# A change to a kernel

A Trainium2 kernel in raw Bass. Each change is traced through the code before it is run; then its result is given, and at the end why.

## The inputs

The reference program's inputs, by name, type and shape:

~~~text
x: float32 [8, 256, 256]
ctx_1024: float32 [8, 120, 256]
mask_BxS2_bf0: bool [8, 120]
mask_BxS2_bk1: bool [8, 120]
L0_attn_Wq: float32 [256, 256]
L0_attn_bq: float32 [256]
L0_attn_Wk: float32 [256, 256]
L0_attn_bk: float32 [256]
L0_attn_Wv: float32 [256, 256]
L0_attn_bv: float32 [256]
L0_attn_Wo: float32 [256, 256]
L0_attn_bo: float32 [256]
L0_xattn_U_w: float32 [256, 256]
L0_xattn_D_param: float32 [1, 256]
L0_ffn_U1: float32 [256, 64]
L0_ffn_V1: float32 [64, 1024]
L0_ffn_b1: float32 [1024]
L0_ffn_U2: float32 [1024, 64]
L0_ffn_V2: float32 [64, 256]
L0_ffn_b2: float32 [256]
~~~

## The kernel

This version passes the check below. Parts that the changes do not touch are left out, as marked.

~~~python
from contextlib import ExitStack
import numpy as np
import concourse.bass as bass
from concourse import mybir
ALU = mybir.AluOpType
ACT = mybir.ActivationFunctionType
AX = mybir.AxisListType
F32 = mybir.dt.float32
F32R = mybir.dt.float32r
BF16 = mybir.dt.bfloat16
U8 = mybir.dt.uint8
P = 128
EPS = 1e-5
MASKED = -3.0e38
Q_PARTS = (0, 0, 0, 1, 1, 2)
K_PARTS = (0, 1, 2, 0, 1, 0)
class Batch:
    def __init__(self, b, parity, turn):
        self.b, self.parity, self.turn = b, parity, turn
def batch_at(pair, k):
    return Batch(2 * pair + k, k % 2, pair + k // 2)
def decoder_layer(nc, io):
    B, S, D = io["x"].shape
    SC = io["ctx"].shape[1]
    NT, NC = S // P, D // P
    H, DH = 16, D // 16
    HC = H // NC
    HG = 4
    NG = H // HG
    W = 32
    F = io["b1"].shape[0] * io["b1"].shape[1]
    NF = F // P
    R = io["u1"].shape[-1]
    NP = len(Q_PARTS)
    KR = NP * DH
    KM = KR + 3
    SCALE = float(DH) ** -0.5
    FT = 2 * NT
    FN = FT * P
    LOADS = {"u1": 2, "v1": 2, "attention": 3, "ffn": 5}
    assert S == 2 * P and D == 2 * P and R == 64 and H % HG == 0 and B % 2 == 0
    ctx = ExitStack()
    with ctx:
        def sb(name, shape, dt=F32):
            return ctx.enter_context(nc.sbuf_tensor(name, shape, dt))
        def sem(name):
            return ctx.enter_context(nc.semaphore(name))
# ... lines 48 to 61 left out
        minus_half, eps_sb = sb("minus_half", [P, FT]), sb("eps", [P, FT])
        xres = sb("xres", [P, B, NT, D])
        cbuf = [sb(f"cbuf{i}", [SC, D]) for i in range(2)]
        stats = [sb(f"stats{i}", [P, FT, 6]) for i in range(3)]
# ... lines 66 to 73 left out
        kp = [sb(f"kp{i}", [P, 3, NC, S], BF16) for i in range(2)]
        qs = [sb(f"qs{i}", [P, H, S], BF16) for i in range(2)]
        ks = [sb(f"ks{i}", [P, H, S], BF16) for i in range(2)]
        vsb = [sb(f"v{i}", [P, NT, H, W]) for i in range(2)]
        smax = sb("smax", [P, NT, H])
        smax_r = sb("smax_r", [P, NT, H])
        smax_p = sb("smax_p", [P, NT, 5, H], BF16)
# ... lines 81 to 101 left out
        bank = [ctx.enter_context(nc.psum_tensor(f"bank{i}", [P, 512], F32)) for i in range(8)]
        def chunks(t):
            return bank[t][:, :].rearrange("p (c n) -> p c n", c=2)
        w_in = {n: sem(n + "_loaded") for n in (*weights, "bq", "bk", "bv", "attention", "ffn")}
        x_in, c_in = [sem(f"x_loaded{i}") for i in range(3)], [sem(f"ctx_loaded{i}") for i in range(2)]
        v_zero = sem("buffers_zeroed")
        ident_ok, const_ok, w_high, w_low = sem("ident_ok"), sem("const_ok"), sem("w_high"), sem("w_low")
# ... lines 109 to 114 left out
        v_ok = sem("v_ready")
        stacked = [[sem(f"stacked{i}_heads{j}") for j in range(2)] for i in range(2)]
        mstacked = [sem(f"max_stacked{i}") for i in range(2)]
        max_ps, max_read = sem("max_scores_in_psum"), sem("max_scores_read")
        msplit, mparts, mT_ps, mT_ok = sem("max_split_step"), sem("max_parts"), sem("maxT_in_psum"), sem("maxT_ready")
        sc_ps, exp_done, av_done, av_evac = sem("scores_in_psum"), sem("probs_ready"), sem("av_group_done"), sem("av_copied")
        att_ps, att_rc, att_ok = sem("att_in_psum"), sem("att_reciprocal"), sem("att_normed")
        attT_ps, attT_h, attT_l = sem("attT_in_psum"), sem("attT_high"), sem("attT_low")
        bo_added, proj_ps, x1_ok = sem("bo_added"), sem("proj_in_psum"), sem("x1_ready")
        x1T_ps, x1T_h, x1T_l = sem("x1T_in_psum"), sem("x1T_high"), sem("x1T_low")
        cT_ps, cT_ok, uq_ps, uq_ok, up_ps, up_ok = (sem(n) for n in ("cT_in_psum", "cT_ready", "uq_in_psum", "uq_ready", "up_in_psum", "up_ready"))
        mask_ok = sem("mask_ok")
        xs_ps, xs_max, xs_neg, xs_exp, xs_rec = (sem(n) for n in ("xs_in_psum", "xs_masked", "xs_negmax", "xs_exp", "xs_reciprocal"))
        xpT_ps, xpT_ok, pv_ps, x2_ok = (sem(n) for n in ("xpT_in_psum", "xpT_ready", "pv_in_psum", "x2_ready"))
        x2T_ps, x2T_h, x2T_l = sem("x2T_in_psum"), sem("x2T_high"), sem("x2T_low")
        low_ps, low_h, low_ok = sem("low_in_psum"), sem("low_high"), sem("low_ready")
        hid_ps, gel_ok, gel_used, r2_ok = (sem(n) for n in ("hidden_in_psum", "gelu_ready", "gelu_used", "rank2_ready"))
        out_ps, b2_added, y_ok, stored = sem("ffn_in_psum"), sem("b2_added"), sem("y_ready"), sem("stored")
        def wait(eng, s, n):
            if not (isinstance(n, int) and n <= 0):
                eng.wait_ge(s, n)
        PAIRS = B // 2
        block = ctx.enter_context(nc.Block())
        def steps(eng, between, heads, last):
            def at(b):
                return [batch_at(0, b + d) if 0 <= b + d < B else None for d in range(4)]
            for b in range(-3, 0):
                between(*at(b))
                heads(*at(b))
            whole = (B - 3) // 2
            with eng.Fori(0, whole) as pair:
                for k in range(2):
                    now = [batch_at(pair, k + d) for d in range(4)]
                    between(*now)
                    heads(*now)
            for b in range(2 * whole, B - 1):
                between(*at(b))
                heads(*at(b))
            between(*at(B - 1))
            last(at(B - 1)[0])
        @block.sync
        def _(sp):
            sp.dma_start(xres[:, 0:1], io["x"][0:1].rearrange("b (t p) d -> p b t d", p=P)).then_inc(x_in[0], 16)
            for n in ("wq", "wk", "wv"):
                sp.dma_start(weights[n][0][:], io[n].rearrange("(c p) n -> p c n", p=P)).then_inc(w_in[n], 16)
            sp.dma_start(xres[:, 1:2], io["x"][1:2].rearrange("b (t p) d -> p b t d", p=P)).then_inc(x_in[1], 16)
            for n in ("uw", "wo"):
                sp.dma_start(weights[n][0][:], io[n].rearrange("(c p) n -> p c n", p=P)).then_inc(w_in[n], 16)
            sp.dma_start(xres[:, 2:B], io["x"][2:B].rearrange("b (t p) d -> p b t d", p=P)).then_inc(x_in[2], 16)
            for half in range(2):
                sp.dma_start(weights["u1"][0][:, :, half * R:(half + 1) * R], io["u1"].rearrange("(c p) n -> p c n", p=P)).then_inc(w_in["u1"], 16)
                sp.dma_start(weights["v1"][0][half * R:(half + 1) * R, :], io["v1"]).then_inc(w_in["v1"], 16)
                sp.dma_start(v2[half * R:(half + 1) * R, :], io["v2"]).then_inc(w_in["ffn"], 16)
            sp.dma_start(u2[:], io["u2"].rearrange("(f p) n -> p f n", p=P)).then_inc(w_in["ffn"], 16)
            sp.dma_start(b1[:], io["b1"]).then_inc(w_in["ffn"], 16)
            sp.dma_start(b2[:], io["b2"].partition_broadcast(P)).then_inc(w_in["ffn"], 16)
            cuts = (("k", 0, part_h), ("q", 0, part_h), ("q", 1, part_m), ("q", 2, part_l), ("k", 1, part_m), ("k", 2, part_l))
            stacks = {"q": (qp, Q_PARTS, qs), "k": (kp, K_PARTS, ks)}
            def stack(e, half):
                for n, level, done in cuts:
                    parts, which, dst = stacks[n]
                    if half == 0:
                        sp.wait_ge(done[n], e.b + 1)
                    for row in (i for i, w in enumerate(which) if w == level):
                        sp.dma_start(
                            dst[e.parity][row * DH:(row + 1) * DH, half * H // 2:(half + 1) * H // 2].rearrange("r (h c) s -> r h (c s)", c=NC),
                            parts[e.parity][half * P // 2:(half + 1) * P // 2, level].rearrange("p c s -> p (c s)")).then_inc(stacked[e.parity][half], 16)
            def heads(post, late, mid, early):
                if early:
                    stack(early, 0)
                if post and mid:
                    sp.wait_ge(pv_ps, post.b + 1)
                    sp.dma_start(cbuf[mid.parity][:], io["ctx"][mid.b]).then_inc(c_in[mid.parity], 16)
            def between(post, late, mid, early):
                if mid:
                    if post:
                        sp.wait_ge(sc_ps, H * (post.b + 1))
                    stack(mid, 1)
            steps(sp, between, heads, lambda post: None)
            def store(b):
                sp.wait_ge(y_ok, b + 1)
                sp.dma_start(io["out"][bass.ds(b, 1)].rearrange("b (t p) d -> p b t d", p=P), xres[:, bass.ds(b, 1)]).then_inc(stored, 16)
            with sp.Fori(0, B) as b:
                store(b)
            sp.wait_ge(stored, 16 * B)
        @block.gpsimd
        def _(pool):
            pool.memset(ident[:], 0.0).then_inc(ident_ok, 1)
            pool.memset(ident_bf[:], 0.0).then_inc(ident_ok, 1)
            pool.memset(minus_half[:], -0.5).then_inc(const_ok, 1)
            pool.memset(eps_sb[:], EPS).then_inc(const_ok, 1)
            pool.wait_ge(ident_ok, 2)
            for m in (ident, ident_bf):
                pool.affine_select(out=m[:], in_=m[:], compare_op=ALU.not_equal, fill=1.0, base=0,
                                   pattern=[[-1, P]], channel_multiplier=1).then_inc(ident_ok, 1)
            pool.wait_ge(const_ok, 2)
            pool.wait_ge(ident_ok, 4)
            def rstd_of(ln, n, tiles):
                pool.wait_ge(ln_mv[ln], n + 1)
                pool.tensor_tensor(var_eps[ln][:, 0:tiles], mv[ln][:, 0:tiles, 1], eps_sb[:, 0:tiles], ALU.add).then_inc(ln_var[ln], 1)
                pool.wait_ge(ln_var[ln], n + 1)
                pool.tensor_tensor(rstd[ln][:, 0:tiles], var_eps[ln][:, 0:tiles], minus_half[:, 0:tiles], ALU.pow).then_inc(ln_rstd[ln], 1)
            def cut(n, whole, rest, parts, e, low_part):
                if not low_part:
                    pool.wait_ge(full[n], e.b + 1)
                    pool.wait_ge(part_h[n], e.b + 1)
                    pool.tensor_tensor(rest[:], whole[:], parts[e.parity][:, 0], ALU.subtract).then_inc(rest1[n], 1)
                else:
                    pool.wait_ge(part_m[n], e.b + 1)
                    pool.tensor_tensor(parts[e.parity][:, 2], rest[:], parts[e.parity][:, 1], ALU.subtract).then_inc(part_l[n], 1)
            def heads(post, late, mid, early):
                if post:
                    rstd_of(1, post.b, NT)
                if late:
                    if isinstance(late.b, int) and late.b == 0:
                        pool.wait_ge(w_in["attention"], 16 * LOADS["attention"])
                    pool.wait_ge(ln_done[0], late.b + 1)
                    pool.tensor_tensor(xres[:, late.b], xres[:, late.b], bo[:, None, :].to_broadcast([P, NT, D]), ALU.add).then_inc(bo_added, 1)
                if early:
                    cut("q", qf, qr, qp, early, False)
                    cut("q", qf, qr, qp, early, True)
                    cut("k", kf, kr, kp, early, False)
                    cut("k", kf, kr, kp, early, True)
                if late and not mid:
                    for i in range(2):
                        rstd_of(2, i, FT)
            def between(post, late, mid, early):
                if early:
                    rstd_of(0, early.b, NT)
            def ffn(i, post, more):
                if post:
                    rstd_of(1, post.b, NT)
                elif more:
                    rstd_of(2, i + 1, FT)
                pool.wait_ge(ln_done[2], i + 1)
                pair = xres[:, bass.ds(2 * i, 2)].rearrange("p b t d -> p (b t) d")
                pool.tensor_tensor(pair, pair, b2[:, None, :].to_broadcast([P, FT, D]), ALU.add).then_inc(b2_added, 1)
            def ffn_first(post):
                pool.wait_ge(w_in["ffn"], 16 * LOADS["ffn"])
                ffn(0, post, True)
            steps(pool, between, heads, ffn_first)
            with pool.Fori(1, PAIRS - 1) as i:
                ffn(i, None, True)
            ffn(PAIRS - 1, None, False)
        @block.vector
        def _(dve):
            def fill_buffers():
                for i in range(2):
                    dve.memset(vsb[i][:], 0.0).then_inc(v_zero, 1)
                dve.memset(smax_p[:], 0.0).then_inc(v_zero, 1)
                dve.wait_ge(v_zero, 3)
                for i in range(2):
                    dve.memset(vsb[i][:, :, :, DH:DH + 1], 1.0).then_inc(v_zero, 1)
            def weight_low(n, order=tuple(weights)):
                whole, high, lo = weights[n]
                dve.wait_ge(w_high, order.index(n) + 1)
                dve.tensor_tensor(lo[:], whole[:], high[:].bitcast(F32), ALU.subtract).then_inc(w_low, 1)
            def norm_stats(ln, n, x, tiles):
                for t in range(tiles):
                    last = dve.bn_stats(stats[ln][:, t], x[:, t])
                last.then_inc(ln_stats[ln], 1)
                dve.wait_ge(ln_stats[ln], n + 1)
                dve.memset(wait_pad[:], 0.0)
                for t in range(tiles):
                    last = dve.bn_aggr(mv[ln][:, t], stats[ln][:, t])
                last.then_inc(ln_mv[ln], 1)
            def norm_apply(ln, n, x, y, tiles):
                dve.wait_ge(ln_rstd[ln], n + 1)
                for t in range(tiles):
                    last = dve.tensor_scalar(y[:, t], x[:, t], mv[ln][:, t, 0:1], rstd[ln][:, t:t + 1], ALU.subtract, ALU.mult)
                last.then_inc(ln_done[ln], 1)
            def low_part(ps, parts, high_ok, lo_ok, n):
                dve.wait_ge(high_ok, n + 1)
                dve.tensor_tensor(parts[1][:], ps, parts[0][:].bitcast(F32), ALU.subtract).then_inc(lo_ok, 1)
            def maximum(mid, h):
                dve.wait_ge(max_ps, H * mid.b + h + 1)
                dve.tensor_reduce(smax[:, :, h], chunks(h % 2), AX.X, ALU.max).then_inc(max_read, 1)
            def post_uq(p):
                dve.wait_ge(uq_ps, p.b + 1)
                for c in range(NC):
                    last = dve.tensor_scalar(uqT[:, c], bank[7][:, 256 + c * SC:256 + (c + 1) * SC], 0.0, dpar[:, c:c + 1], ALU.max, ALU.mult)
                last.then_inc(uq_ok, 1)
            def post_mask(p, scores):
                dve.wait_ge(xs_ps, p.b + 1)
                dve.tensor_scalar(neg_mask[:], mask_u8[:, p.b], MASKED, None, ALU.mult).then_inc(mask_ok, 1)
                dve.wait_ge(mask_ok, p.b + 1)
                dve.memset(wait_pad[:], 0.0)
                for t in range(NT):
                    last = dve.tensor_tensor_reduce(xsc[:, t], bank[scores][:, t * SC:(t + 1) * SC], neg_mask[:], 1.0, MASKED,
                                                    ALU.add, ALU.max, xmax[:, t:t + 1])
                last.then_inc(xs_max, 1)
                dve.wait_ge(xs_max, p.b + 1)
                dve.tensor_scalar(xneg[:], xmax[:], 4.0, -0.25, ALU.mult, ALU.mult).then_inc(xs_neg, 1)
            def post_sum(p):
                dve.wait_ge(xs_exp, p.b + 1)
                dve.reciprocal(xrec[:], xsum[:]).then_inc(xs_rec, 1)
            def post_add(p, values):
                dve.wait_ge(xs_rec, p.b + 1)
                dve.wait_ge(pv_ps, p.b + 1)
                for t in range(NT):
                    last = dve.scalar_tensor_tensor(out=xres[:, p.b, t], in0=bank[values][:, t * D:(t + 1) * D], scalar=xrec[:, t:t + 1],
                                                    in1=x1[:, t], op0=ALU.mult, op1=ALU.add)
                last.then_inc(x2_ok, 1)
            def heads(post, late, mid, early):
                for h in range(H):
                    if mid and 1 <= h < H - 1:
                        maximum(mid, h + 1)
                    if early and isinstance(early.b, int) and early.b == 0:
                        for n in {2: ("wk", "wv"), 5: ("uw", "wo"), 7: ("u1", "v1")}.get(h, ()):
                            weight_low(n)
                        if h == 8:
                            for i in range(2):
                                dve.memset(ks[i][KR:P], 1.0).then_inc(const_ok, 1)
                    if post:
                        if h == 0:
                            norm_stats(1, post.b, x1, NT)
                        if h == 1:
                            norm_apply(1, post.b, x1, x1n, NT)
                        if h == 4:
                            low_part(chunks(6), x1T, x1T_h, x1T_l, post.b)
                        if h == 9:
                            post_mask(post, 6)
                        if h == 12:
                            post_sum(post)
                        if h == 14:
                            post_add(post, 7)
                    if late and not mid:
                        if h == 2:
                            ffn_stats(0)
                        if h == 3:
                            ffn_norm(0)
                        if h == 6:
                            ffn_turned(0, (0, 1))
                        if h == 7:
                            ffn_stats(1)
                        if h == 8:
                            ffn_norm(1)
                        if h == 14:
                            ffn_low(0)
            def between(post, late, mid, early):
                if early:
                    if isinstance(early.b, int) and early.b <= 2:
                        dve.wait_ge(x_in[early.b], 16)
                    norm_stats(0, early.b, xres[:, early.b], NT)
                    if isinstance(early.b, int) and early.b == 0:
                        fill_buffers()
                if late:
                    dve.wait_ge(max_read, H * (late.b + 1))
                    dve.tensor_scalar(smax_p[:, :, 0], smax[:], -1.0, None, ALU.mult).then_inc(msplit, 1)
                    dve.wait_ge(msplit, 3 * late.b + 1)
                    dve.scalar_tensor_tensor(out=smax_r[:], in0=smax[:], scalar=-1.0, in1=smax_p[:, :, 0], op0=ALU.mult, op1=ALU.subtract).then_inc(msplit, 1)
                    dve.wait_ge(msplit, 3 * late.b + 2)
                    dve.tensor_copy(smax_p[:, :, 1], smax_r[:]).then_inc(msplit, 1)
                    dve.wait_ge(msplit, 3 * late.b + 3)
                    dve.tensor_tensor(smax_p[:, :, 2], smax_r[:], smax_p[:, :, 1], ALU.subtract).then_inc(mparts, 1)
                if mid:
                    if isinstance(mid.b, int) and mid.b == 0:
                        dve.wait_ge(w_in["bv"], 16)
                    dve.wait_ge(qkv_ps["v"], mid.b + 1)
                    dve.tensor_tensor(vsb[mid.parity][:, :, :, 0:DH], bank[6][:, :].rearrange("p (t h w) -> p t h w", t=NT, w=DH),
                                      bv[:, None, :].to_broadcast([P, NT, D]).rearrange("p t (h w) -> p t h w", w=DH), ALU.add).then_inc(v_ok, 1)
                if post:
                    n = post.b
                    if isinstance(n, int) and n == 0:
                        dve.wait_ge(w_in["attention"], 16 * LOADS["attention"])
                    dve.wait_ge(cT_ps, n + 1)
                    dve.tensor_copy(cT[:], bank[7][:, 0:NC * SC].rearrange("p (c n) -> p c n", c=NC)).then_inc(cT_ok, 1)
                if early:
                    wait(dve, xT_ps, early.b)
                    norm_apply(0, early.b, xres[:, early.b], xn, NT)
                    if isinstance(early.b, int) and early.b == 0:
                        weight_low("wq")
                if post:
                    for t in range(NT):
                        rows = bank[2 + t][:, :].rearrange("p (h w) -> p h w", w=W)
                        dve.wait_ge(att_ps, NT * n + t + 1)
                        dve.reciprocal(att_rec[:, t], rows[:, :, DH]).then_inc(att_rc, 1)
                        dve.wait_ge(att_rc, NT * n + t + 1)
                        dve.tensor_tensor(att[:, t].rearrange("p (h w) -> p h w", w=DH), rows[:, :, 0:DH],
                                          att_rec[:, t, :, None].to_broadcast([P, H, DH]), ALU.mult).then_inc(att_ok, 1)
                    post_uq(post)
                    low_part(chunks(5), attT, attT_h, attT_l, n)
                if early:
                    low_part(chunks(6), xT, xT_h, xT_l, early.b)
                if mid:
                    for h in range(2):
                        maximum(mid, h)
                if post:
                    dve.wait_ge(proj_ps, n + 1)
                    dve.wait_ge(bo_added, n + 1)
                    dve.tensor_tensor(x1[:], xres[:, n], chunks(4), ALU.add).then_inc(x1_ok, 1)
                    dve.wait_ge(x1_ok, n + 1)
            def pair_of(i):
                return xres[:, bass.ds(2 * i, 2)].rearrange("p b t d -> p (b t) d")
            def ffn_stats(i):
                norm_stats(2, i, pair_of(i), FT)
            def ffn_norm(i):
                wait(dve, x2T_ps, NC * i)
                norm_apply(2, i, pair_of(i), x2n, FT)
            def ffn_turned(i, banks):
                for c in range(NC):
                    dve.wait_ge(x2T_h, NC * i + c + 1)
                    dve.tensor_tensor(x2T[1][:, c], bank[banks[c]][:, :], x2T[0][:, c].bitcast(F32), ALU.subtract).then_inc(x2T_l, 1)
            def ffn_low(i):
                dve.wait_ge(low_ps, i + 1)
                wait(dve, hid_ps, NF * i)
                dve.tensor_copy(low[:], bank[5][:, :]).then_inc(low_h, 1)
                dve.wait_ge(low_h, i + 1)
                dve.tensor_tensor(low[R:P], bank[5][R:P, :], low[R:P].bitcast(F32), ALU.subtract).then_inc(low_ok, 1)
            def ffn_out(i, half):
                dve.wait_ge(out_ps, 2 * i + half + 1)
                dve.wait_ge(b2_added, i + 1)
                y = xres[:, 2 * i + half]
                dve.tensor_tensor(y, y, chunks((4, 2)[half]), ALU.add).then_inc(y_ok, 1)
            def ffn(i, post, before, more):
                if post:
                    norm_stats(1, post.b, x1, NT)
                elif more:
                    ffn_stats(i + 1)
# ... lines 434 to 443 left out
                if post:
                    low_part(chunks(2), x1T, x1T_h, x1T_l, post.b)
                    post_mask(post, 2)
                if more:
# ... lines 448 to 452 left out
                if post:
                    post_add(post, 6)
                    dve.wait_ge(x2_ok, B)
            steps(dve, between, heads, lambda post: ffn(0, post, False, True))
            with dve.Fori(1, PAIRS - 1) as i:
                ffn(i, None, True, True)
            ffn(PAIRS - 1, None, True, False)
            for half in range(2):
                ffn_out(PAIRS - 1, half)
        @block.scalar
        def _(act):
# ... lines 464 to 471 left out
            def weight_high(n):
                act.wait_ge(w_in[n], 16 * LOADS.get(n, 1))
                act.activation(weights[n][1][:], weights[n][0][:], ACT.Copy).then_inc(w_high, 1)
            def high_part(ps, parts, ps_ok, high_ok, n):
                act.wait_ge(ps_ok, n + 1)
                act.activation(parts[0][:], ps, ACT.Copy).then_inc(high_ok, 1)
            def project_out(n, t, whole, parts, bias, e):
                act.wait_ge(qkv_ps[n], e.b + 1)
                if isinstance(e.b, int) and e.b == 0:
                    act.wait_ge(w_in["b" + n], 16)
                for c in range(NC):
                    last = act.activation(whole[:, c], chunks(t)[:, c], ACT.Identity, bias=bias[:, c:c + 1])
                last.then_inc(full[n], 1)
                for c in range(NC):
                    last = act.activation(parts[e.parity][:, 0, c], chunks(t)[:, c], ACT.Identity, bias=bias[:, c:c + 1])
                last.then_inc(part_h[n], 1)
            def middle_part(n, rest, parts, e):
                act.wait_ge(rest1[n], e.b + 1)
                act.activation(parts[e.parity][:, 1], rest[:], ACT.Copy).then_inc(part_m[n], 1)
            def softmax_head(s, h):
                g = h // HG
                if h % HG == 0 and g >= 2:
                    act.wait_ge(av_done, NG * s.b + g - 1)
                act.wait_ge(sc_ps, H * s.b + h + 1)
                act.activation(probs[g % 2][:, h % HG], chunks(2 + h % 2), ACT.Exp, scale=SCALE).then_inc(exp_done, 1)
            def copy_attention(s, half):
                act.wait_ge(av_done, NG * s.b + 2 * half + 2)
                act.activation(att_raw[:, 2 * half:2 * half + 2], chunks(4), ACT.Copy).then_inc(av_evac, 1)
            def post_exp(p):
                act.wait_ge(xs_neg, p.b + 1)
                for t in range(NT):
                    last = act.activation(xp[:, t], xsc[:, t], ACT.Exp, bias=xneg[:, t:t + 1], accum_out=xsum[:, t:t + 1])
                last.then_inc(xs_exp, 1)
            def post_up(p, t):
                act.wait_ge(up_ps, p.b + 1)
                act.activation(upT[:], chunks(t), ACT.Relu).then_inc(up_ok, 1)
            def post_xpT(p, t):
                act.wait_ge(xpT_ps, p.b + 1)
                act.activation(xpT[:], bank[t][0:SC, 0:S], ACT.Copy).then_inc(xpT_ok, 1)
            def heads(post, late, mid, early):
                for h in range(H):
                    if late:
                        softmax_head(late, h)
                        if h == 10:
                            copy_attention(late, 0)
                    if early:
                        if isinstance(early.b, int) and early.b == 0:
                            for n in {1: ("wk", "wv"), 5: ("uw", "wo"), 7: ("u1", "v1")}.get(h, ()):
                                weight_high(n)
                        if h == 2:
                            project_out("q", 5, qf, qp, bq, early)
                        if h == (7 if late else 3):
                            project_out("k", 7, kf, kp, bk, early)
                        if h == (6 if late else 4):
                            middle_part("q", qr, qp, early)
                        if h == (11 if late else 6):
                            middle_part("k", kr, kp, early)
                    if post:
                        if h == 3:
                            high_part(chunks(6), x1T, x1T_ps, x1T_h, post.b)
                        if h == 6:
                            post_up(post, 6)
                        if h == 10:
                            post_exp(post)
                        if h == 12:
                            post_xpT(post, 5)
                    if late and not mid and h == 5:
                        ffn_turned(0, (0, 1))
            def between(post, late, mid, early):
                if post:
                    copy_attention(post, 1)
                if late:
                    act.wait_ge(mT_ps, late.b + 1)
                    act.activation(smax_T[:], bank[5][0:3 * H, 0:S // 2].bitcast(BF16), ACT.Copy).then_inc(mT_ok, 1)
                    act.wait_ge(mT_ok, late.b + 1)
                    act.dma_start(qs[late.parity][KR:KM], smax_T[:]).then_inc(mstacked[late.parity], 16)
                if post:
                    high_part(chunks(5), attT, attT_ps, attT_h, post.b)
                if early:
                    if isinstance(early.b, int) and early.b == 0:
                        weight_high("wq")
                    high_part(chunks(6), xT, xT_ps, xT_h, early.b)
            def ffn_turned(i, banks):
                for c in range(NC):
                    act.wait_ge(x2T_ps, NC * i + c + 1)
                    act.activation(x2T[0][:, c], bank[banks[c]][:, :], ACT.Copy).then_inc(x2T_h, 1)
            def ffn(i, post, more):
                for f in range(NF):
# ... lines 560 to 564 left out
                    if post and f == 3:
                        high_part(chunks(2), x1T, x1T_ps, x1T_h, post.b)
                    if post and f == 5:
                        post_up(post, 2)
# ... lines 569 to 571 left out
            def ffn_first(post):
                act.wait_ge(w_in["ffn"], 16 * LOADS["ffn"])
                ffn(0, post, True)
            steps(act, between, heads, ffn_first)
            with act.Fori(1, PAIRS - 1) as i:
                ffn(i, None, True)
            ffn(PAIRS - 1, None, False)
        @block.tensor
        def _(pe):
            pe.wait_ge(ident_ok, 4)
            parts_of = {n: (h, l) for n, (_, h, l) in weights.items()}
            def products(out, left, right, first=True, last=True):
                terms = ((0, 0), (0, 1), (1, 0))
                for n, (i, j) in enumerate(terms):
                    mm = pe.matmul(out, left[i], right[j], start=first and n == 0, stop=last and n == len(terms) - 1)
                return mm
            def to_channels(t, x, tiles):
                for c in range(NC):
                    for k in range(tiles):
                        last = pe.transpose(bank[t][:, c * S + k * P:c * S + (k + 1) * P], x[:, k, c * P:(c + 1) * P], ident[:])
                return last
            def project_rows(t, name, x):
                w = parts_of[name]
                for m in range(NC):
                    for c in range(NC):
                        last = products(chunks(t)[:, m], [w[i][:, c, m * P:(m + 1) * P] for i in range(2)], [x[i][:, c] for i in range(2)], c == 0, c == NC - 1)
                return last
            def project_tokens(t, name, x, tiles=range(NT)):
                w = parts_of[name]
                for k in tiles:
                    for c in range(NC):
                        last = products(chunks(t)[:, k], [x[i][:, c, k * P:(k + 1) * P] for i in range(2)], [w[i][:, c] for i in range(2)], c == 0, c == NC - 1)
                return last
            def max_scores(m, h):
                if h % (H // 2) == 0:
                    pe.wait_ge(stacked[m.parity][h // (H // 2)], 2 * NP * 16 * (m.turn + 1))
                if h >= 2:
                    pe.wait_ge(max_read, H * m.b + h - 1)
                for t in range(NT):
                    last = pe.matmul(chunks(h % 2)[:, t], qs[m.parity][0:KR, h, t * P:(t + 1) * P], ks[m.parity][0:KR, h], start=True, stop=True)
                last.then_inc(max_ps, 1)
            def scores(s, h):
                if h == 0:
                    pe.wait_ge(mstacked[s.parity], 16 * (s.turn + 1))
                if h >= 2:
                    pe.wait_ge(exp_done, H * s.b + h - 1)
                for t in range(NT):
                    last = pe.matmul(chunks(2 + h % 2)[:, t], ks[s.parity][0:KM, h, t * P:(t + 1) * P], qs[s.parity][0:KM, h], start=True, stop=True)
                last.then_inc(sc_ps, 1)
            def attend(s, g, post):
                if g == 0 and post:
                    pe.wait_ge(x1_ok, post.b + 1)
                if g == 2:
                    pe.wait_ge(av_evac, 2 * s.b + 1)
                pe.wait_ge(exp_done, H * s.b + HG * (g + 1))
                for t in range(NT):
                    for j in range(HG):
                        last = pe.matmul(chunks(4)[j * W:(j + 1) * W, g % 2], vsb[s.parity][:, t, HG * g + j], probs[g % 2][:, j, t],
                                         start=t == 0, stop=t == NT - 1, tile_position=(0, j * W))
                last.then_inc(av_done, 1)
            def post_x1T(p, t):
                pe.wait_ge(ln_done[1], p.b + 1)
                to_channels(t, x1n, NT).then_inc(x1T_ps, 1)
            def post_up(p, t):
                pe.wait_ge(x1T_l, p.b + 1)
                project_rows(t, "uw", x1T).then_inc(up_ps, 1)
            def post_xs(p, b):
                pe.wait_ge(uq_ok, p.b + 1)
                pe.wait_ge(up_ok, p.b + 1)
                for t in range(NT):
                    for c in range(NC):
                        last = pe.matmul(bank[b][:, t * SC:(t + 1) * SC], upT[:, c, t * P:(t + 1) * P], uqT[:, c], start=c == 0, stop=c == NC - 1)
                last.then_inc(xs_ps, 1)
            def post_xpT(p, b):
                pe.wait_ge(xs_exp, p.b + 1)
                for t in range(NT):
                    last = pe.transpose(bank[b][0:SC, t * P:(t + 1) * P], xp[:, t], ident[:])
                last.then_inc(xpT_ps, 1)
            def post_pv(p, b):
                pe.wait_ge(xpT_ok, p.b + 1)
                for t in range(NT):
                    last = pe.matmul(chunks(b)[:, t], xpT[:, t * P:(t + 1) * P], cbuf[p.parity][:], start=True, stop=True)
                last.then_inc(pv_ps, 1)
            def heads(post, late, mid, early):
                for h in range(H):
                    if early and h == 1:
                        pe.wait_ge(xT_l, early.b + 1)
                        if isinstance(early.b, int) and early.b == 0:
                            pe.wait_ge(w_low, 1)
                        if late and not post:
                            pe.wait_ge(mT_ok, late.b + 1)
                        project_rows(5, "wq", xT).then_inc(qkv_ps["q"], 1)
                    if mid and 1 <= h < H - 1:
                        max_scores(mid, h + 1)
                    if late and 1 <= h < H - 1:
                        scores(late, h + 1)
                    if late and h % HG == 1 and h > HG:
                        attend(late, h // HG - 1, post)
                    if early and h == (6 if late else 2):
                        if isinstance(early.b, int) and early.b == 0:
                            pe.wait_ge(w_low, 2)
                        project_rows(7, "wk", xT).then_inc(qkv_ps["k"], 1)
                    if post:
                        if h == 3:
                            post_x1T(post, 6)
                        if h == 5:
                            post_up(post, 6)
                        if h == 8:
                            post_xs(post, 6)
                        if h == 12:
                            if early:
                                pe.wait_ge(part_h["q"], early.b + 1)
                            post_xpT(post, 5)
                        if h == 14:
                            if early:
                                pe.wait_ge(part_h["k"], early.b + 1)
                            post_pv(post, 7)
                    if late and not mid:
                        if h == 4:
                            ffn_turn(0, (0, 1))
                        if h == 14:
                            low_rank(0)
            def between(post, late, mid, early):
                def values(tiles):
                    return project_tokens(6, "wv", xT, tiles)
                if mid:
                    if isinstance(mid.b, int) and mid.b == 0:
                        pe.wait_ge(w_low, 3)
                    values([0])
                if post:
                    n = post.b
                    attend(post, NG - 1, None)
                if late:
                    pe.wait_ge(mparts, late.b + 1)
# ... lines 706 to 711 left out
                if post:
                    pe.wait_ge(c_in[post.parity], 16 * (post.turn + 1))
                    if mid:
                        pe.wait_ge(part_h["k"], mid.b + 1)
                    if not late:
                        pe.wait_ge(x2_ok, n)
                    for c in range(NC):
                        last = pe.transpose(bank[7][:, c * SC:(c + 1) * SC], cbuf[post.parity][:, c * P:(c + 1) * P], ident[0:SC, 0:SC])
                    last.then_inc(cT_ps, 1)
                if mid:
# ... lines 722 to 737 left out
                if post:
                    pe.wait_ge(att_ok, NT * (n + 1))
                    if late:
                        pe.wait_ge(mT_ok, late.b + 1)
                    else:
                        pe.wait_ge(low_ok, 1)
                    to_channels(5, att, NT).then_inc(attT_ps, 1)
# ... lines 745 to 749 left out
                if late:
                    if isinstance(late.b, int) and late.b == 0:
                        pe.wait_ge(const_ok, 4)
                        pe.wait_ge(v_zero, 5)
                    for h in range(2):
                        scores(late, h)
                if post:
                    if isinstance(n, int) and n == 0:
                        pe.wait_ge(w_low, 5)
                    if not late:
# ... lines 760 to 763 left out
            def ffn_turn(i, banks):
                pe.wait_ge(ln_done[2], i + 1)
                for c in range(NC):
                    for t in range(FT):
                        last = pe.transpose(bank[banks[c]][:, t * P:(t + 1) * P], x2n[:, t, c * P:(c + 1) * P], ident[:])
                    last.then_inc(x2T_ps, 1)
            def low_rank(i):
                pe.wait_ge(x2T_l, NC * (i + 1))
                if isinstance(i, int) and i == 0:
                    pe.wait_ge(w_low, len(weights))
                u1 = parts_of["u1"]
                for c in range(NC):
                    last = products(bank[5][:, :], [u1[k][:, c] for k in range(2)], [x2T[k][:, c] for k in range(2)], c == 0, c == NC - 1)
                last.then_inc(low_ps, 1)
            def hidden(i, f):
                if f == 0:
                    pe.wait_ge(low_ok, i + 1)
                wait(pe, gel_ok, NF * i + f - 1)
                for k in range(2):
                    last = pe.matmul(bank[f % 2][:, :], parts_of["v1"][k][:, f * P:(f + 1) * P], low[:], start=k == 0, stop=k == 1)
                last.then_inc(hid_ps, 1)
            def rank(i, f):
                pe.wait_ge(gel_ok, NF * i + f + 2)
                for k in range(2):
                    last = pe.matmul(bank[3][k * R:(k + 1) * R, :], u2[:, f + k], gel[(f + k) % 4][:], start=f == 0, stop=f == NF - 2,
                                     tile_position=(0, k * R))
                last.then_inc(gel_used, 1)
            def ffn(i, post, more):
# ... lines 792 to 812 left out
                pe.wait_ge(r2_ok, i + 1)
                for half in range(2):
                    if post and half == 1:
                        post_pv(post, 6)
                    for t in range(NT):
                        k = half * NT + t
                        last = pe.matmul(chunks((4, 2)[half])[:, t], rank2[:, k * P:(k + 1) * P], v2[:], start=True, stop=True)
                    last.then_inc(out_ps, 1)
            steps(pe, between, heads, lambda post: ffn(0, post, True))
            with pe.Fori(1, PAIRS - 1) as i:
                ffn(i, None, True)
            ffn(PAIRS - 1, None, False)
INS = ("x", "ctx", "mask", "wq", "wk", "wv", "wo", "uw", "bq", "bk", "bv", "bo", "dpar", "u1", "v1", "b1", "u2", "v2", "b2")
def kernel(x, ctx_1024, mask_BxS2_bf0, mask_BxS2_bk1, L0_attn_Wq, L0_attn_bq, L0_attn_Wk, L0_attn_bk, L0_attn_Wv, L0_attn_bv,
           L0_attn_Wo, L0_attn_bo, L0_xattn_U_w, L0_xattn_D_param, L0_ffn_U1, L0_ffn_V1, L0_ffn_b1, L0_ffn_U2, L0_ffn_V2, L0_ffn_b2):
    import concourse.bacc as bacc
    from concourse.bass_utils import run_bass_kernel_spmd
    heads, D = 16, x.shape[-1]
    chunks, dh = D // P, D // heads
    def head_minor(w):
        w = np.asarray(w)
        w4 = w.reshape(2, heads // 2 // chunks, chunks, dh, *w.shape[1:])
        return np.transpose(w4, (2, 0, 3, 1, *range(4, w4.ndim))).reshape(w.shape)
    def columns(v):
        return np.asarray(v).reshape(-1, P).T
    laid = {
        "x": x, "ctx": ctx_1024, "mask": mask_BxS2_bk1,
        "wq": head_minor(L0_attn_Wq).T, "wk": head_minor(L0_attn_Wk).T, "wv": np.asarray(L0_attn_Wv).T, "wo": np.asarray(L0_attn_Wo).T,
        "uw": np.asarray(L0_xattn_U_w).T, "bq": columns(head_minor(L0_attn_bq)), "bk": columns(head_minor(L0_attn_bk)),
        "bv": L0_attn_bv, "bo": L0_attn_bo, "dpar": columns(L0_xattn_D_param), "u1": L0_ffn_U1, "v1": L0_ffn_V1,
        "b1": columns(L0_ffn_b1), "u2": L0_ffn_U2, "v2": L0_ffn_V2, "b2": L0_ffn_b2,
    }
    nc = bacc.Bacc("TRN2", target_bir_lowering=False, num_devices=1)
    arrays, io = {}, {}
    for name in INS:
        a = np.ascontiguousarray(laid[name])
        arrays[f"in_{name}"] = a
        io[name] = nc.dram_tensor(f"in_{name}", a.shape, mybir.dt.from_np(a.dtype), kind="ExternalInput").ap()
    io["out"] = nc.dram_tensor("out_y", x.shape, F32, kind="ExternalOutput").ap()
    decoder_layer(nc, io)
    return run_bass_kernel_spmd(nc, [arrays], core_ids=[0]).results[0]["out_y"]
~~~

## The check

Each version is built for the chip and then run in the instruction-level simulator with its race detector on. The run must end, and the outputs must be finite and agree with the reference within bounds. A version can fail by a data race, a semaphore race, a deadlock, NaN or inf, wrong values, a read of memory that it has not written, or a refusal by the build. The simulator fills memory that was never written with NaN and refuses most reads of bytes that still belong to an earlier tile.

## Change 1, to the kernel above

~~~diff
--- before.py
+++ after.py
@@ -133,6 +133,8 @@
         def wait(eng, s, n):
             if not (isinstance(n, int) and n <= 0):
                 eng.wait_ge(s, n)
+        def place(h):
+            return h % HC * NC + h // HC
         PAIRS = B // 2
         block = ctx.enter_context(nc.Block())
         def steps(eng, between, heads, last):
@@ -173,22 +175,23 @@
             def stack(e, half):
                 for n, level, done in cuts:
                     parts, which, dst = stacks[n]
-                    if half == 0:
+                    if half != 1:
                         sp.wait_ge(done[n], e.b + 1)
                     for row in (i for i, w in enumerate(which) if w == level):
-                        sp.dma_start(
-                            dst[e.parity][row * DH:(row + 1) * DH, half * H // 2:(half + 1) * H // 2].rearrange("r (h c) s -> r h (c s)", c=NC),
-                            parts[e.parity][half * P // 2:(half + 1) * P // 2, level].rearrange("p c s -> p (c s)")).then_inc(stacked[e.parity][half], 16)
+                        rows, part = dst[e.parity][row * DH:(row + 1) * DH], parts[e.parity][:, level]
+                        if half is None:
+                            sp.dma_start(rows.rearrange("r (h c) s -> r h (c s)", c=NC), part.rearrange("p c s -> p (c s)")).then_inc(stacked[e.parity][1], 16)
+                        else:
+                            sp.dma_start(rows.rearrange("r (h c) s -> r h c s", c=NC)[:, :, half], part[:, half]).then_inc(stacked[e.parity][half], 16)
             def heads(post, late, mid, early):
                 if early:
-                    stack(early, 0)
+                    stack(early, 0 if late else None)
                 if post and mid:
                     sp.wait_ge(pv_ps, post.b + 1)
                     sp.dma_start(cbuf[mid.parity][:], io["ctx"][mid.b]).then_inc(c_in[mid.parity], 16)
             def between(post, late, mid, early):
-                if mid:
-                    if post:
-                        sp.wait_ge(sc_ps, H * (post.b + 1))
+                if mid and post:
+                    sp.wait_ge(sc_ps, H * (post.b + 1))
                     stack(mid, 1)
             steps(sp, between, heads, lambda post: None)
             def store(b):
@@ -288,7 +291,7 @@
                 dve.tensor_tensor(parts[1][:], ps, parts[0][:].bitcast(F32), ALU.subtract).then_inc(lo_ok, 1)
             def maximum(mid, h):
                 dve.wait_ge(max_ps, H * mid.b + h + 1)
-                dve.tensor_reduce(smax[:, :, h], chunks(h % 2), AX.X, ALU.max).then_inc(max_read, 1)
+                dve.tensor_reduce(smax[:, :, place(h)], chunks(h % 2), AX.X, ALU.max).then_inc(max_read, 1)
             def post_uq(p):
                 dve.wait_ge(uq_ps, p.b + 1)
                 for c in range(NC):
@@ -352,12 +355,6 @@
                         if h == 14:
                             ffn_low(0)
             def between(post, late, mid, early):
-                if early:
-                    if isinstance(early.b, int) and early.b <= 2:
-                        dve.wait_ge(x_in[early.b], 16)
-                    norm_stats(0, early.b, xres[:, early.b], NT)
-                    if isinstance(early.b, int) and early.b == 0:
-                        fill_buffers()
                 if late:
                     dve.wait_ge(max_read, H * (late.b + 1))
                     dve.tensor_scalar(smax_p[:, :, 0], smax[:], -1.0, None, ALU.mult).then_inc(msplit, 1)
@@ -367,6 +364,12 @@
                     dve.tensor_copy(smax_p[:, :, 1], smax_r[:]).then_inc(msplit, 1)
                     dve.wait_ge(msplit, 3 * late.b + 3)
                     dve.tensor_tensor(smax_p[:, :, 2], smax_r[:], smax_p[:, :, 1], ALU.subtract).then_inc(mparts, 1)
+                if early:
+                    if isinstance(early.b, int) and early.b <= 2:
+                        dve.wait_ge(x_in[early.b], 16)
+                    norm_stats(0, early.b, xres[:, early.b], NT)
+                    if isinstance(early.b, int) and early.b == 0:
+                        fill_buffers()
                 if mid:
                     if isinstance(mid.b, int) and mid.b == 0:
                         dve.wait_ge(w_in["bv"], 16)
@@ -603,12 +606,17 @@
                         last = products(chunks(t)[:, k], [x[i][:, c, k * P:(k + 1) * P] for i in range(2)], [w[i][:, c] for i in range(2)], c == 0, c == NC - 1)
                 return last
             def max_scores(m, h):
-                if h % (H // 2) == 0:
-                    pe.wait_ge(stacked[m.parity][h // (H // 2)], 2 * NP * 16 * (m.turn + 1))
+                if h == 0:
+                    if isinstance(m.b, int) and m.b < 2:
+                        pe.wait_ge(stacked[m.parity][1], 2 * NP * 16)
+                    else:
+                        pe.wait_ge(stacked[m.parity][0], 2 * NP * 16 * m.turn)
+                if h == HC:
+                    pe.wait_ge(stacked[m.parity][1], 2 * NP * 16 * (m.turn + 1))
                 if h >= 2:
                     pe.wait_ge(max_read, H * m.b + h - 1)
                 for t in range(NT):
-                    last = pe.matmul(chunks(h % 2)[:, t], qs[m.parity][0:KR, h, t * P:(t + 1) * P], ks[m.parity][0:KR, h], start=True, stop=True)
+                    last = pe.matmul(chunks(h % 2)[:, t], qs[m.parity][0:KR, place(h), t * P:(t + 1) * P], ks[m.parity][0:KR, place(h)], start=True, stop=True)
                 last.then_inc(max_ps, 1)
             def scores(s, h):
                 if h == 0:
@@ -616,7 +624,7 @@
                 if h >= 2:
                     pe.wait_ge(exp_done, H * s.b + h - 1)
                 for t in range(NT):
-                    last = pe.matmul(chunks(2 + h % 2)[:, t], ks[s.parity][0:KM, h, t * P:(t + 1) * P], qs[s.parity][0:KM, h], start=True, stop=True)
+                    last = pe.matmul(chunks(2 + h % 2)[:, t], ks[s.parity][0:KM, place(h), t * P:(t + 1) * P], qs[s.parity][0:KM, place(h)], start=True, stop=True)
                 last.then_inc(sc_ps, 1)
             def attend(s, g, post):
                 if g == 0 and post:
@@ -831,8 +839,8 @@
     chunks, dh = D // P, D // heads
     def head_minor(w):
         w = np.asarray(w)
-        w4 = w.reshape(2, heads // 2 // chunks, chunks, dh, *w.shape[1:])
-        return np.transpose(w4, (2, 0, 3, 1, *range(4, w4.ndim))).reshape(w.shape)
+        w4 = w.reshape(chunks, heads // chunks, dh, *w.shape[1:])
+        return np.transpose(w4, (0, 2, 1, *range(3, w4.ndim))).reshape(w.shape)
     def columns(v):
         return np.asarray(v).reshape(-1, P).T
     laid = {
~~~

### Trace

1. The diff in order.
- `place(h)` is new: `h % HC * NC + h // HC`, with HC = 8 and NC = 2.
- SP `stack`: `half` may be 0, 1 or None. It touches `qs`/`ks` rows 0 to 95, `qp`/`kp` and `stacked[parity][0/1]`.
- SP `heads` passes `0 if late else None`; SP `between` stacks half 1 only with both `mid` and `post`.
- DVE `maximum` writes `smax[:, :, place(h)]`.
- DVE `between`: the early `norm_stats`/`fill_buffers` block moves after the late max split.
- PE `max_scores`: new waits on `stacked`, operands at `place(h)`. PE `scores`: operands at `place(h)`.
- Host `head_minor`: new permutation for Wq, Wk, bq and bk.

2. Does the new permutation agree with the stack and `place`? `w.reshape(chunks, heads // chunks, dh, ...)` gives head = c*8 + hh; transposing by (0, 2, 1) puts that head's row r at channel c*128 + r*8 + hh. After projection, partition r*8 + hh of chunk c holds it. In the None form, `"r (h c) s -> r h (c s)"` sends partition p = r*8 + hh, chunk c, to row r, slot hh*2 + c. For h = 0, 7, 8, 15 `place` gives 0, 14, 1, 15, which are hh*2 + c. The biases take the same permutation (shape (256,) to (2, 8, 16)). Slot place(h) holds true head h, and V stays in natural order, so `vsb[..., HG * g + j]` meets the right probabilities. Values agree.

3. Shapes of the DMAs. None: destination [16, 8, 512], source [128, 512], 65536 elements each. Half form: `rearrange("r (h c) s -> r h c s")[:, :, half]` is [16, 8, 256] and `part[:, half]` is [128, 256], 32768 each. Flattened, both run r, hh, s. The destination's later dims step by 512 and 1 elements inside a row of 4096, so partitions come from dim 0. The source has its partition dim of 128 first. The Trainium skill's DMA page warns of later dims that step whole partitions; neither written pattern does so. Descriptors are short of the 65,535 limit by far. Legal.

4. Does the max row still line up? `maximum` fills `smax` in slot order; h = 0..15 covers all 16 slots once, so none stays unwritten. The split keeps the last axis H, and `qs[late.parity][KR:KM], smax_T[:]` copies that order into rows 96 to 98. `scores` reads `qs[...][0:KM, place(h)]`, so the row maximum at that slot belongs to the same head. The transposes of the parts (706 to 711) are left out and unchanged; they carry an index order the writer and reader share.

5. Which batches use which form? Step b has post = b, late = b+1, mid = b+2, early = b+3.
- b = -3: early 0, late None, so None. b = -2: early 1, late None, so None.
- b = -1: early 2, late 0, so half 0. `between` at b = 0: mid 2, post 0, so half 1.
- Middle: early b+3 with late b+1; next step mid b+3 with post b+1. Both conditions name the same batch, so the halves always pair.
- Last: early B-1 at b = B-4; half 1 at b = B-3, where mid is B-1. `at(B-1)` has no mid.
No batch is missed or stacked twice.

6. Semaphore counts. Per stack call: q rows 3+2+1, k rows 3+2+1, 12 DMAs, 192 = 2*NP*16.
- Batch 0 (parity 0, turn 0): `stacked[0][1]` = 192, `stacked[0][0]` = 0. At h == 0 the wait is `[1] >= 192`; at h == 8 it is again 192.
- Batch 2 (turn 1): `[0]` reaches 192, wait 192*1; `[1]` reaches 384, wait 192*2.
- Batch 3, parity 1, likewise. Batch 4 (turn 2): 384 and 576.
In the Fori `mid` is `batch_at(pair, k + 2)`, at least 2, not an int, so it takes the else branch rightly; turn = pair + 1 for both k. In the tail mid is also at least 2. Counts hold.

7. Can another increment meet those waits early? `[0]` for batch 4 is raised by `stack(4, 0)`, which first waits `part_h["k"] >= 5`. That comes from PE's projection of batch 4 in heads of step 1, after PE passed the batch 2 wait in `between` of step 0. `[1]` for batch 2 follows `sc_ps >= 16`, which PE reaches after batch 0's max waits. Each wait needs the whole sum of its DMAs. No semaphore race.

8. Does half 0 overwrite slots that late still reads? `stack(early, 0)` writes even slots, heads 0 to 7 under `place`. The first cut is `("k", 0, part_h)`: `part_h["k"]` is raised by ACT's `project_out("k", ...)` at `h == (7 if late else 3)`, after `softmax_head(late, 7)`, which waits `sc_ps` for head 7. So scores 0 to 7 have completed before any of the 12 DMAs. Half 1 writes odd slots, heads 8 to 15, after `sc_ps >= H * (post.b + 1)`. For None the buffer has had no reader. The old split rested on the same head numbers; `place` maps them to even and odd slots exactly. Closed by the wait on `part_h["k"]`.

9. The even and odd slots interleave: could DMA writes and PE reads touch the same bytes? A slot is 256 bf16, 512 bytes per partition; even slots are written while scores 8 to 15 read odd ones, and later odd are written while `max_scores` 0 to 7 read even ones. The bytes are disjoint. Would bounding extents be taken as a conflict? The passing code has two unordered loads into `weights["u1"][0][:, :, half * R:(half + 1) * R]`, whose extents interleave over NC in the same way. So interleaved footprints are told apart.

10. Reads of `qp`/`kp`: half 0 now reads chunk 0 of all partitions, half 1 chunk 1. Who protects batch e's parts from batch e+2? PE passes `stacked[...][1]` at h == 8 of `max_scores` (step with mid = e), and for e at least 2 also `[0]`, before projecting q of e+2 in the next step; ACT's write waits `qkv_ps["q"]`. For batches 0 and 1 all DMAs raise `[1]`, which is waited. Half 1 has no `done` wait, but SP passed all of them in `stack(e, 0)`. Closed.

11. DVE move. The late block needs `max_read`, raised by DVE's own earlier `maximum`, then its own `msplit`; it waits for nobody new. Its first `tensor_scalar` now follows `maximum(..., 15)` more closely, but `wait_ge(max_read, H * (late.b + 1))` is a completion wait, which the VectorE page asks for in a same-engine read after write. `norm_stats` keeps its `x_in` wait, its `ln_stats` wait and the `wait_pad` memset. `norm_apply` still comes later and waits `ln_rstd`; Pool only sees `ln_mv` later. At early.b = 0 late is None, so `fill_buffers` still precedes every use of `smax_p`. The next `maximum(mid, ...)` overwrites `smax` after the split's `msplit` waits, as it did. No cycle: nothing in the late block depends on the early statistics of that step.

12. Does PE wait longer into a cycle? For batch 0, `max_scores` h == 0 now needs all 12 full DMAs; SP issues them in `heads` of step -3 after only `part_h/m/l`, from ACT and Pool, fed by PE's projections already issued in that step. The call sites in PE `between` are partly left out (722 to 737), but they come after those projections. No hang follows.

13. Forecast: no fault found in layout, counts, order or shapes. The riskiest new access is the strided half 0 write into `qs`/`ks` while late's scores run; it is closed by `sp.wait_ge(done[n], e.b + 1)` on `part_h["k"]` behind `softmax_head(late, 7)`. Some doubt stays on the left-out lines. A pass is expected.

Verdict before the run: it passes the check (chance of passing: 88 in 100).

### Result

The version passed the check.

## Why change 1 passed

A near version failed with a data race:

~~~text
RaceCondition: Single-core race (core 0)
WRITE(ks1) without proper synchronization with prior op WRITE(ks1) that updates stacked1_heads1 to 16, but this WRITE only waited on stacked1_heads1 >= 0. Both are SDMA packets (numbered per (queue, engine) ring, over the whole run, in the order their producers registered them): prior is packets on HWDGE queue of SP (qSPDynamicHW) engines 0,1,2,3,4,5,6,7,8,9,10,11,12,13,14,15 (#29 on engine 0); current is packets on HWDGE queue of SP (qSPDynamicHW) engines 0,1,2,3,4,5,6,7,8,9,10,11,12,13,14,15 (#41 on engine 0): same ring (engine 0), but no packet from #29 up to (not including) #41 carries DMB [cut]
[cut]
~~~

From that version to this one:

~~~diff
--- before.py
+++ after.py
@@ -191,7 +191,6 @@
                     sp.dma_start(cbuf[mid.parity][:], io["ctx"][mid.b]).then_inc(c_in[mid.parity], 16)
             def between(post, late, mid, early):
-                if mid and late:
-                    if post:
-                        sp.wait_ge(sc_ps, H * (post.b + 1))
+                if mid and post:
+                    sp.wait_ge(sc_ps, H * (post.b + 1))
                     stack(mid, 1)
             steps(sp, between, heads, lambda post: None)
~~~

The likeliest place to break is which batches take which form. SP `heads` calls `stack(early, 0 if late else None)`: batches 0 and 1 (steps -3 and -2, `late` None) are copied whole, on `stacked[parity][1]`. From batch 2 on, half 0 goes first and `stack(mid, 1)` must finish it. `if mid and post:` names exactly those batches, because `mid` and `post` in one step were `early` and `late` in the step before.

The near version tested `if mid and late:`. At b = -1, `mid` is batch 1, `late` is batch 0 and `post` is None, so `stack(1, 1)` ran without any `sc_ps` wait. It also skipped `done[n]`, which is for `half != 1`. It rewrote the odd slots of `ks1` already written whole. The message shows this: two writes of `ks1`, the prior raising `stacked1_heads1` to 16, the current having waited for 0. Packets #29 and #41 lie 12 apart, likely one per DMA of a stack call.

The rule comes from the message and the DMA page: the writes of two DMAs on one queue are not ordered by the queue, and a wait on the completion semaphore orders them. The code's batch arithmetic decides that no second write is issued. The repeat would also add 192 to `stacked[1][1]`, enough for batch 3's wait of 384 too early (not run).

On a chip. No chip run of this version is shown, and a pass in the simulator leaves that open.

The trace in hindsight. Step 5 decided it: it pairs the None form with batches 0 and 1 and the halves with batches 2 to B-1, and finds none "stacked twice". Recounted: 12 DMAs and 192 per call, waits of 192, 384 and 576, and slots 0, 14, 1, 15. Step 13 ranked the half 0 write as riskiest, while the near version broke at the condition for half 1. Step 9 was an inference about the checker from the `u1` loads; the pass settles that doubt in the simulator. Steps 4, 7, 10 and 12 rested in part on left-out PE lines.

To carry over. When a pipelined copy is split into halves with a whole form for the first batches, list for each step which batch meets each condition, prologue included, so that no batch is copied twice: DMAs on one queue do not order their writes.
